# Sharing the one-hot construction of the table lookups between VectorE and ScalarE, with the input transposes and one table load moved earlier or later in the schedule

A Trainium2 kernel in raw Bass, reviewed for correctness before it was run.

## The reference

~~~python
import numpy as np
import jax
import jax.numpy as jnp
def _softmax(x, axis=-1):
    return jax.nn.softmax(x, axis=axis)
def _gelu(x):
    return jax.nn.gelu(x, approximate=True)
def _silu(x):
    return jax.nn.silu(x)
def _sigmoid(x):
    return jax.nn.sigmoid(x)
def _layernorm(x, axis=-1, eps=1e-05):
    m = jnp.mean(x, axis=axis, keepdims=True)
    v = jnp.var(x, axis=axis, keepdims=True)
    return (x - m) / jnp.sqrt(v + eps)
def _scatter_add(tgt, idx, src, axis=0):
    return tgt.at[idx].add(src)
def _segment_sum(src, seg, n):
    return jax.ops.segment_sum(src, seg, n)
kernel_name = 'mk_dlrm_tower_d1_rec_r8_993cc0'
def setup_inputs(seed: int=0):
    np.random.seed(seed)
    _w = jnp.asarray
    def _rec_inputs():
        import jax
        import jax.numpy as jnp
        _tk = jax.random.key(seed)
        ids = jnp.stack([jax.random.randint(jax.random.fold_in(_tk, 200 + f), (512,), 0, v, jnp.int32) for f, v in enumerate([1000, 1250, 125000, 1250, 1250, 1000, 12500, 1250, 12500, 12500, 12500, 1000, 1250, 1250, 1250, 12500, 1000, 1000, 1250, 1000, 1000, 1000, 1250, 12500, 12500, 1000])], axis=1)
        tbl_0 = 0.05 * jax.random.normal(jax.random.fold_in(_tk, 500 + 0), (1000, 128), jnp.float32)
        tbl_1 = 0.05 * jax.random.normal(jax.random.fold_in(_tk, 500 + 1), (1250, 128), jnp.float32)
        tbl_2 = 0.05 * jax.random.normal(jax.random.fold_in(_tk, 500 + 2), (125000, 128), jnp.float32)
        tbl_3 = 0.05 * jax.random.normal(jax.random.fold_in(_tk, 500 + 3), (1250, 128), jnp.float32)
        tbl_4 = 0.05 * jax.random.normal(jax.random.fold_in(_tk, 500 + 4), (1250, 128), jnp.float32)
        tbl_5 = 0.05 * jax.random.normal(jax.random.fold_in(_tk, 500 + 5), (1000, 128), jnp.float32)
        tbl_6 = 0.05 * jax.random.normal(jax.random.fold_in(_tk, 500 + 6), (12500, 128), jnp.float32)
        tbl_7 = 0.05 * jax.random.normal(jax.random.fold_in(_tk, 500 + 7), (1250, 128), jnp.float32)
        tbl_8 = 0.05 * jax.random.normal(jax.random.fold_in(_tk, 500 + 8), (12500, 128), jnp.float32)
        tbl_9 = 0.05 * jax.random.normal(jax.random.fold_in(_tk, 500 + 9), (12500, 128), jnp.float32)
        tbl_10 = 0.05 * jax.random.normal(jax.random.fold_in(_tk, 500 + 10), (12500, 128), jnp.float32)
        tbl_11 = 0.05 * jax.random.normal(jax.random.fold_in(_tk, 500 + 11), (1000, 128), jnp.float32)
        tbl_12 = 0.05 * jax.random.normal(jax.random.fold_in(_tk, 500 + 12), (1250, 128), jnp.float32)
        tbl_13 = 0.05 * jax.random.normal(jax.random.fold_in(_tk, 500 + 13), (1250, 128), jnp.float32)
        tbl_14 = 0.05 * jax.random.normal(jax.random.fold_in(_tk, 500 + 14), (1250, 128), jnp.float32)
        tbl_15 = 0.05 * jax.random.normal(jax.random.fold_in(_tk, 500 + 15), (12500, 128), jnp.float32)
        tbl_16 = 0.05 * jax.random.normal(jax.random.fold_in(_tk, 500 + 16), (1000, 128), jnp.float32)
        tbl_17 = 0.05 * jax.random.normal(jax.random.fold_in(_tk, 500 + 17), (1000, 128), jnp.float32)
        tbl_18 = 0.05 * jax.random.normal(jax.random.fold_in(_tk, 500 + 18), (1250, 128), jnp.float32)
        tbl_19 = 0.05 * jax.random.normal(jax.random.fold_in(_tk, 500 + 19), (1000, 128), jnp.float32)
        tbl_20 = 0.05 * jax.random.normal(jax.random.fold_in(_tk, 500 + 20), (1000, 128), jnp.float32)
        tbl_21 = 0.05 * jax.random.normal(jax.random.fold_in(_tk, 500 + 21), (1000, 128), jnp.float32)
        tbl_22 = 0.05 * jax.random.normal(jax.random.fold_in(_tk, 500 + 22), (1250, 128), jnp.float32)
        tbl_23 = 0.05 * jax.random.normal(jax.random.fold_in(_tk, 500 + 23), (12500, 128), jnp.float32)
        tbl_24 = 0.05 * jax.random.normal(jax.random.fold_in(_tk, 500 + 24), (12500, 128), jnp.float32)
        tbl_25 = 0.05 * jax.random.normal(jax.random.fold_in(_tk, 500 + 25), (1000, 128), jnp.float32)
        _rk = jax.random.fold_in(_tk, 7)
        r_dense_features = -0.000520686 + 1.00062 * jax.random.normal(jax.random.fold_in(_rk, 101), (512, 128), jnp.float32)
        W_top1 = 0.0405887 * jax.random.normal(jax.random.fold_in(_tk, 801), (607, 512), jnp.float32)
        W_top2 = 0.0441942 * jax.random.normal(jax.random.fold_in(_tk, 802), (512, 256), jnp.float32)
        W_top3 = 0.0625 * jax.random.normal(jax.random.fold_in(_tk, 803), (256, 1), jnp.float32)
        b_top1 = jnp.zeros((512,), jnp.float32)
        b_top2 = jnp.zeros((256,), jnp.float32)
        return (r_dense_features, ids, tbl_0, tbl_1, tbl_2, tbl_3, tbl_4, tbl_5, tbl_6, tbl_7, tbl_8, tbl_9, tbl_10, tbl_11, tbl_12, tbl_13, tbl_14, tbl_15, tbl_16, tbl_17, tbl_18, tbl_19, tbl_20, tbl_21, tbl_22, tbl_23, tbl_24, tbl_25, W_top1, b_top1, W_top2, b_top2, W_top3)
    r_dense_features, ids, tbl_0, tbl_1, tbl_2, tbl_3, tbl_4, tbl_5, tbl_6, tbl_7, tbl_8, tbl_9, tbl_10, tbl_11, tbl_12, tbl_13, tbl_14, tbl_15, tbl_16, tbl_17, tbl_18, tbl_19, tbl_20, tbl_21, tbl_22, tbl_23, tbl_24, tbl_25, W_top1, b_top1, W_top2, b_top2, W_top3 = _rec_inputs()
    def _L0_rec_setup():
        import jax, jax.numpy as jnp
        import numpy as np
        F = 26
        N = F + 1
        _TRIU_I, _TRIU_J = np.triu_indices(N, k=1)
        key = jax.random.key(seed)
        k1, k2 = jax.random.split(key)
        B, D = (2048, 128)
        dense_features = jax.random.normal(k1, (B, D), dtype=jnp.float32)
        sparse_features = jax.random.normal(k2, (B, F, D), dtype=jnp.float32)
        return {'dense_features': dense_features, 'sparse_features': sparse_features}
    _L0_rec_all = _L0_rec_setup()
    _L0_rec_in = {k: v for k, v in _L0_rec_all.items() if k in ()}
    del _L0_rec_all
    return {'r_dense_features': r_dense_features, 'ids': ids, 'tbl_0': tbl_0, 'tbl_1': tbl_1, 'tbl_2': tbl_2, 'tbl_3': tbl_3, 'tbl_4': tbl_4, 'tbl_5': tbl_5, 'tbl_6': tbl_6, 'tbl_7': tbl_7, 'tbl_8': tbl_8, 'tbl_9': tbl_9, 'tbl_10': tbl_10, 'tbl_11': tbl_11, 'tbl_12': tbl_12, 'tbl_13': tbl_13, 'tbl_14': tbl_14, 'tbl_15': tbl_15, 'tbl_16': tbl_16, 'tbl_17': tbl_17, 'tbl_18': tbl_18, 'tbl_19': tbl_19, 'tbl_20': tbl_20, 'tbl_21': tbl_21, 'tbl_22': tbl_22, 'tbl_23': tbl_23, 'tbl_24': tbl_24, 'tbl_25': tbl_25, 'W_top1': W_top1, 'b_top1': b_top1, 'W_top2': W_top2, 'b_top2': b_top2, 'W_top3': W_top3}
def reference(r_dense_features, ids, tbl_0, tbl_1, tbl_2, tbl_3, tbl_4, tbl_5, tbl_6, tbl_7, tbl_8, tbl_9, tbl_10, tbl_11, tbl_12, tbl_13, tbl_14, tbl_15, tbl_16, tbl_17, tbl_18, tbl_19, tbl_20, tbl_21, tbl_22, tbl_23, tbl_24, tbl_25, W_top1, b_top1, W_top2, b_top2, W_top3):
    import jax
    import jax.numpy as jnp
    def _L0_rec_ref(dense_features, sparse_features):
        import jax, jax.numpy as jnp
        import numpy as np
        F = 26
        N = F + 1
        _TRIU_I, _TRIU_J = np.triu_indices(N, k=1)
        combined = jnp.concatenate([dense_features[:, None, :], sparse_features], axis=1)
        interactions = jnp.einsum('bnd,bmd->bnm', combined, combined)
        interactions_flat = interactions[:, _TRIU_I, _TRIU_J]
        return jnp.concatenate([dense_features, interactions_flat], axis=1)
    e = jnp.stack([tbl_0[ids[:, 0]], tbl_1[ids[:, 1]], tbl_2[ids[:, 2]], tbl_3[ids[:, 3]], tbl_4[ids[:, 4]], tbl_5[ids[:, 5]], tbl_6[ids[:, 6]], tbl_7[ids[:, 7]], tbl_8[ids[:, 8]], tbl_9[ids[:, 9]], tbl_10[ids[:, 10]], tbl_11[ids[:, 11]], tbl_12[ids[:, 12]], tbl_13[ids[:, 13]], tbl_14[ids[:, 14]], tbl_15[ids[:, 15]], tbl_16[ids[:, 16]], tbl_17[ids[:, 17]], tbl_18[ids[:, 18]], tbl_19[ids[:, 19]], tbl_20[ids[:, 20]], tbl_21[ids[:, 21]], tbl_22[ids[:, 22]], tbl_23[ids[:, 23]], tbl_24[ids[:, 24]], tbl_25[ids[:, 25]]], axis=1)
    z = _L0_rec_ref(r_dense_features, e)
    z = z.reshape(z.shape[0], -1)
    h = jnp.concatenate([z, r_dense_features], axis=1)
    h = jnp.maximum(h @ W_top1 + b_top1, 0.0)
    h = jnp.maximum(h @ W_top2 + b_top2, 0.0)
    y = h @ W_top3
    return y
_drawn_inputs = setup_inputs
def setup_inputs(seed=0):
    import zlib
    import numpy as np
    out = dict(_drawn_inputs(seed))
    spreads = {'b_top1': (0.0, 0.1), 'b_top2': (0.0, 0.1)}
    factors = {}
    for name, (base, spread) in spreads.items():
        noise = np.random.default_rng([zlib.crc32(name.encode()), seed]).standard_normal(out[name].shape)
        drawn = base * np.exp(spread * noise) if base else spread * noise
        out[name] = jnp.asarray(drawn.astype(out[name].dtype))
    for name, factor in factors.items():
        out[name] = (out[name] * factor).astype(out[name].dtype)
    return out
~~~

## The kernel before

This version passed the check below.

~~~python
from contextlib import ExitStack
import concourse.bass as bass
from concourse import mybir
F32 = mybir.dt.float32
F32R = mybir.dt.float32r
I32 = mybir.dt.int32
ALU = mybir.AluOpType
ACT = mybir.ActivationFunctionType
P = 128
LOOKUP = [0, 16, 17, 19, 20, 21, 25]
BANK = 512
SLOTS = 32
PACK = P // SLOTS
NCH = 3
WARM = 14
def chunk_blocks(n_features):
    blocks, at = [], 0
    for c in range(0, n_features - 1, NCH):
        blocks.append((c, c + 1, at, n_features - 1 - c))
        at += n_features - 1 - c
    return blocks, at
def gather_groups(n_tables):
    groups = []
    for f in range(n_tables):
        if f in LOOKUP:
            continue
        if groups and groups[-1][-1] == f - 1 and len(groups[-1]) < BANK // P:
            groups[-1].append(f)
        else:
            groups.append([f])
    return sorted(groups, key=lambda g: -len(g))
def steps(tiles, groups, lookups, gram_banks, spread_banks):
    order = []
    for o in range(lookups):
        order.append(("lookup", 0, o))
        if 1 <= o <= groups:
            order.append(("group", 0, o - 1))
    order += [("group", 0, g) for g in range(lookups - 1, groups)]
    for t in range(tiles):
        last = t == tiles - 1
        if t and not last:
            order += [("layer2", t - 1, m) for m in range(2)]
        order += [("gram", t, q) for q in range(gram_banks // 2)]
        if t and not last:
            order.append(("layer3", t - 1, 0))
        order += [("gram", t, q) for q in range(gram_banks // 2, gram_banks)]
        if not last:
            order.append(("dense", t, 0))
        order += [("spread", t, b) for b in range(spread_banks)]
        if not last:
            order += [("group", t + 1, 0), ("group", t + 1, 1)]
        order += [("pairs", t, h) for h in range(2)]
        if not last:
            order.append(("group", t + 1, 2))
        order += [("layer1", t, h) for h in range(2)]
        if t + 1 < tiles - 1:
            order += [("group", t + 1, g) for g in range(3, groups)]
        elif not last:
            order += [("group", t + 1, g) for g in range(3, groups - 2)]
            order += [("layer2", t, m) for m in range(2)] + [("group", t + 1, groups - 2)]
            order += [("layer3", t, 0), ("dense", t + 1, 0), ("group", t + 1, groups - 1)]
    order += [("layer2", tiles - 1, m) for m in range(2)] + [("layer3", tiles - 1, 0)]
    return order
def build(nc, dense, ids, lookup_ids, tables, W1, W1_pairs, b1, W2, b2, W3, out):
    B, D = dense.shape
    NF = len(tables)
    N = NF + 1
    TILES = B // P
    PACKS = P // PACK
    PAIRS = N * (N - 1) // 2
    BLOCKS, CH = chunk_blocks(N)
    H1, H2 = W1.shape[1], W2.shape[1]
    K1, K2 = H1 // P, H2 // P
    GROUPS = gather_groups(NF)
    NG = len(GROUPS)
    GATHERED = [f for g in GROUPS for f in g]
    COL = {f: i for i, f in enumerate(GATHERED)}
    NL = len(LOOKUP)
    ROWS = tables[LOOKUP[0]].shape[0]
    RCH = -(-ROWS // P)
    RP = ROWS // RCH
    WORK = 4
    RING = 3
    CBANK = BANK // P
    GB = PACKS // CBANK
    BANKS_OF_BLOCKS = [[0, 7], [1, 6], [2, 5, 8], [3, 4]]
    STEPS = steps(TILES, NG, NL, GB, len(BANKS_OF_BLOCKS))
    COPIED_BY = {"gram": ["VA"] * GB, "spread": ["V", "A"] * 2, "pairs": ["V", "A"], "layer2": ["V", "A"],
                 "layer3": ["A"]}
    work = [(what, t, i) for what, t, i in STEPS if what in COPIED_BY]
    NC = K1 + K2 + K2
    assert N % NCH == 0 and CH <= P and K1 == 4 and RP * RCH == ROWS and PACKS == SLOTS and K2 == 2
    with ExitStack() as ctx:
        def sb(name, shape, dt):
            return ctx.enter_context(nc.sbuf_tensor(name, shape, dt))
        def banks(name, n):
            return [ctx.enter_context(nc.psum_tensor(f"{name}{i}", [P, BANK], F32)) for i in range(n)]
        def sem(name):
            return ctx.enter_context(nc.semaphore(name))
        ident = sb("ident", [P, P], F32)
        idx = sb("idx", [P, TILES, NF], I32)
        emb = sb("emb", [P, 2, len(GATHERED), D], F32)
        dense_sb = sb("dense_sb", [P, TILES, D], F32)
        xt = sb("xt", [P, B, SLOTS], F32)
        dense_t = sb("dense_t", [P, B], F32)
        rowid_i = sb("rowid_i", [P, RCH], I32)
        rowid = sb("rowid", [P, RCH], F32)
        want = sb("want", [RP, RING, B], I32)
        table = sb("table", [RP, RING, RCH * D], F32)
        part = [sb(f"part{k}", [RP, RING, RCH * D], F32R) for k in range(2)]
        hot = sb("hot", [RP, RING, RCH, B], F32R)
        gram = sb("gram", [P, N, PACKS], F32)
        z = sb("z", [NCH * PACKS, PACK, CH], F32)
        zt = sb("zt", [CH, NCH, P], F32)
        w1a = sb("w1a", [P, H1], F32)
        w1z = sb("w1z", [CH, NCH, H1], F32)
        w1d = sb("w1d", [P, H1], F32)
        w2 = sb("w2", [P, K1, H2], F32)
        small = sb("small", [NC, P], F32)
        cols = sb("cols", [P, NC], F32)
        h1 = sb("h1", [P, K1, P], F32)
        h2 = sb("h2", [P, K2, P], F32)
        y = sb("y", [1, B], F32)
        tr_ps = banks("tr_ps", 2)
        work_ps = banks("work_ps", WORK)
        mm_ps = banks("mm_ps", 2)
        b1_col, b2_col, w3_col = cols[:, 0:K1], cols[:, K1:K1 + K2], cols[:, K1 + K2:NC]
        s_idx = sem("s_idx")
        s_dense = sem("s_dense")
        s_small = sem("s_small")
        s_w1 = sem("s_w1")
        s_w1z = sem("s_w1z")
        s_w2 = sem("s_w2")
        s_out = sem("s_out")
        s_want = [sem(f"s_want{o}") for o in range(NL)]
        s_table = [sem(f"s_table{o}") for o in range(NL)]
        s_emb = [[sem(f"s_emb{t}_{g}") for g in range(NG)] for t in range(TILES)]
        s_zero = sem("s_zero")
        s_ident = sem("s_ident")
        s_iota = sem("s_iota")
        s_pad = sem("s_pad")
        s_rowid = sem("s_rowid")
        s_part0 = sem("s_part0")
        s_part1 = sem("s_part1")
        s_hot = sem("s_hot")
        s_w1sum = sem("s_w1sum")
        s_zero_col = sem("s_zero_col")
        s_look = sem("s_look")
        s_lcopy = sem("s_lcopy")
        s_tr = sem("s_tr")
        s_tra = sem("s_tra")
        s_work = sem("s_work")
        s_wv = sem("s_wv")
        s_wa = sem("s_wa")
        s_l1 = sem("s_l1")
        s_h1v = sem("s_h1v")
        s_h1a = sem("s_h1a")
        FIRST = 2
        def tr_use(t, g):
            return FIRST + t * NG + g
        def use(what, t, i):
            return work.index((what, t, i))
        def work_bank(what, t, i):
            return work_ps[use(what, t, i) % WORK]
        def copies(engine, u):
            return sum(engine in COPIED_BY[what][i] for what, _, i in work[:u + 1])
        def layer1_ps(m):
            return mm_ps[m // (K1 // 2)][:, m % (K1 // 2) * P:(m % (K1 // 2) + 1) * P]
        def gram_to_sb(copy, t, q, j):
            quad = slice(j * SLOTS, (j + 1) * SLOTS)
            src = work_bank("gram", t, q)[quad, :].rearrange("p (i n) -> p i n", i=CBANK)
            return copy(gram[quad, 0:N - 1, q * CBANK:(q + 1) * CBANK].rearrange("p c i -> p i c"),
                        src[:, :, j * (N - 1):(j + 1) * (N - 1)])
        def columns_to_z(copy, t, b):
            for i, block in enumerate(BANKS_OF_BLOCKS[b]):
                _, r, at, n = BLOCKS[block]
                src = work_bank("spread", t, b)[0:NCH * PACKS, i * P:(i + 1) * P].rearrange("p (j r) -> p j r", j=PACK)
                last = copy(z[:, :, at:at + n], src[:, :, r:r + n])
            return last
        def pairs_to_zt(copy, t, h):
            n = PACK // 2
            src = work_bank("pairs", t, h)[0:CH, 0:n * NCH * PACKS]
            return copy(zt[:].rearrange("p k (q j) -> p j k q", j=PACK)[:, h * n:(h + 1) * n],
                        src.rearrange("p (j k q) -> p j k q", j=n, k=NCH))
        block = ctx.enter_context(nc.Block())
        @block.sync
        def _(sp):
            sp.dma_start(idx[:], ids.rearrange("(t p) f -> p t f", p=P)).then_inc(s_idx, 16)
            full = RP // 16 * 16
            def load_table(o):
                if o >= RING:
                    sp.wait_ge(s_part1, o - RING + 1)
                sp.dma_start(want[:, o % RING, :], lookup_ids[o].partition_broadcast(RP)).then_inc(s_want[o], 16)
                rows = tables[LOOKUP[o]].rearrange("(p c) d -> p (c d)", c=RCH)
                sp.dma_start(table[0:full, o % RING, :], rows[0:full]).then_inc(s_table[o], 16)
                sp.dma_start(table[full:RP, o % RING, :], rows[full:RP]).then_inc(s_table[o], 16)
            load_table(0)
            sp.dma_start(dense_sb[:], dense.rearrange("(t p) d -> p t d", p=P)).then_inc(s_dense, 16)
            sp.dma_start(small[0:K1, :], b1.rearrange("(k p) -> k p", p=P)).then_inc(s_small, 16)
            sp.dma_start(small[K1:K1 + K2, :], b2.rearrange("(k p) -> k p", p=P)).then_inc(s_small, 16)
            sp.dma_start(small[K1 + K2:NC, :], W3.rearrange("(k p) o -> k (p o)", p=P)).then_inc(s_small, 16)
            for o in range(1, RING):
                load_table(o)
            sp.dma_start(w1a[:], W1[0:D, :]).then_inc(s_w1, 16)
            sp.dma_start(w1d[:], W1[D + PAIRS:2 * D + PAIRS, :]).then_inc(s_w1, 16)
            sp.dma_start(w1z[:], W1_pairs.rearrange("k p n -> p k n")).then_inc(s_w1z, 16)
            sp.dma_start(w2[:], W2.rearrange("(k p) n -> p k n", p=P)).then_inc(s_w2, 16)
            for o in range(RING, NL):
                load_table(o)
            sp.wait_ge(s_wa, copies("A", len(work) - 1))
            sp.dma_start(out.rearrange("b o -> o b"), y[:]).then_inc(s_out, 16)
            sp.wait_ge(s_out, 16)
        @block.gpsimd
        def _(pool):
            nc.gpsimd.memset(ident[:], 0.0).then_inc(s_zero, 1)
            nc.gpsimd.iota(rowid_i[:], pattern=[[1, RCH]], base=0, channel_multiplier=RCH).then_inc(s_iota, 1)
            pool.wait_ge(s_zero, 1)
            nc.gpsimd.affine_select(out=ident[:], in_=ident[:], compare_op=ALU.not_equal, fill=1.0, base=0,
                                    pattern=[[-1, P]], channel_multiplier=1).then_inc(s_ident, 1)
            pool.wait_ge(s_idx, 16)
            for t in range(TILES):
                for g, group in enumerate(GROUPS):
                    if t >= 2:
                        pool.wait_ge(s_tr, tr_use(t - 2, g) + 1)
                    for f in group:
                        nc.gpsimd.indirect_dma_start(
                            out=emb[:, t % 2, COL[f], :], out_offset=None, in_=tables[f],
                            in_offset=bass.IndirectOffsetOnAxis(ap=idx[:, t, f:f + 1], axis=0),
                        ).then_inc(s_emb[t][g], 16)
        @block.tensor
        def _(pe):
            def warm():
                pe.wait_ge(s_ident, 1)
                for _ in range(WARM):
                    nc.tensor.matmul(work_ps[0][:, 0:P], ident[:], ident[:], start=True, stop=True)
            def inputs():
                pe.wait_ge(s_dense, 16)
                for t in range(TILES):
                    last = nc.tensor.transpose(tr_ps[0][:, t * P:(t + 1) * P], dense_sb[:, t, :], ident[:])
                last.then_inc(s_tr, 1)
                pe.wait_ge(s_small, 48)
                nc.tensor.transpose(tr_ps[1][:, 0:NC], small[:], ident[0:NC, 0:NC]).then_inc(s_tr, 1)
            def lookup(o):
                if o >= 2:
                    pe.wait_ge(s_lcopy, o - 1)
                for k, made in enumerate((s_part0, s_part1)):
                    pe.wait_ge(made, o + 1)
                    for c in range(RCH):
                        if k == 0:
                            pe.wait_ge(s_hot, o * RCH + c + 1)
                        last = nc.tensor.matmul(mm_ps[o % 2][:, 0:B], part[k][:, o % RING, c * D:(c + 1) * D],
                                                hot[:, o % RING, c, :], start=(c == 0 and k == 0),
                                                stop=(c == RCH - 1 and k == 1))
                last.then_inc(s_look, 1)
            def group(t, g):
                u = tr_use(t, g)
                pe.wait_ge(s_emb[t][g], 16 * len(GROUPS[g]))
                pe.wait_ge(s_tra, u - 1)
                for i, f in enumerate(GROUPS[g]):
                    last = nc.tensor.transpose(tr_ps[u % 2][:, i * P:(i + 1) * P], emb[:, t % 2, COL[f], :],
                                               ident[:])
                last.then_inc(s_tr, 1)
            def bank_free(u):
                if u >= WORK:
                    pe.wait_ge(s_wv, copies("V", u - WORK))
                    pe.wait_ge(s_wa, copies("A", u - WORK))
            def gram_bank(t, q):
                if q == 0:
                    pe.wait_ge(s_tra, tr_use(t, NG - 1) + 1)
                    pe.wait_ge(s_lcopy, NL)
                    pe.wait_ge(s_pad, 1)
                bank_free(use("gram", t, q))
                for i in range(CBANK):
                    s = t * P + (q * CBANK + i) * PACK
                    dst = work_bank("gram", t, q)[:, i * P:i * P + PACK * (N - 1)]
                    last = nc.tensor.matmul(
                        dst.rearrange("p (s n) -> p s n", s=PACK),
                        xt[:, s:s + PACK, :].rearrange("p s n -> p (s n)"), xt[:, s:s + PACK, 0:N - 1],
                        start=True, stop=True)
                last.then_inc(s_work, 1)
            def spread(t, b):
                u = use("gram", t, GB - 1)
                pe.wait_ge(s_wv, copies("V", u))
                pe.wait_ge(s_wa, copies("A", u))
                pe.wait_ge(s_zero_col, 1)
                bank_free(use("spread", t, b))
                for i, block in enumerate(BANKS_OF_BLOCKS[b]):
                    c = BLOCKS[block][0]
                    last = nc.tensor.transpose(work_bank("spread", t, b)[0:NCH * PACKS, i * P:(i + 1) * P],
                                               gram[:, c:c + NCH, :].rearrange("p c q -> p (c q)"), ident[:])
                last.then_inc(s_work, 1)
            def pairs(t, h):
                u = use("spread", t, len(BANKS_OF_BLOCKS) - 1)
                pe.wait_ge(s_wv, copies("V", u))
                pe.wait_ge(s_wa, copies("A", u))
                bank_free(use("pairs", t, h))
                for i in range(PACK // 2):
                    at = i * NCH * PACKS
                    last = nc.tensor.transpose(work_bank("pairs", t, h)[0:CH, at:at + NCH * PACKS],
                                               z[:, h * PACK // 2 + i, :], ident[0:NCH * PACKS, 0:NCH * PACKS])
                last.then_inc(s_work, 1)
            def layer1_dense(t):
                if t == 0:
                    pe.wait_ge(s_w1sum, 1)
                    pe.wait_ge(s_lcopy, NL)
                else:
                    pe.wait_ge(s_h1v, 2 * t)
                    pe.wait_ge(s_h1a, 2 * t)
                for m in range(K1):
                    nc.tensor.matmul(layer1_ps(m), w1a[:, m * P:(m + 1) * P], dense_t[:, t * P:(t + 1) * P],
                                     start=(m % (K1 // 2) == 0), stop=False, skip_group_check=True)
            def layer1_pairs(t, h):
                if t == 0:
                    pe.wait_ge(s_w1z, 16)
                u = use("pairs", t, 1)
                pe.wait_ge(s_wv, copies("V", u))
                pe.wait_ge(s_wa, copies("A", u))
                for m in range(h * K1 // 2, (h + 1) * K1 // 2):
                    for k in range(NCH):
                        last = nc.tensor.matmul(layer1_ps(m), w1z[:, k, m * P:(m + 1) * P], zt[:, k, :],
                                                start=False, stop=(k == NCH - 1), skip_group_check=True)
                last.then_inc(s_l1, 1)
            def layer2(t):
                if t == 0:
                    pe.wait_ge(s_w2, 16)
                for m in range(K2):
                    bank_free(use("layer2", t, m))
                for k in range(K1):
                    pe.wait_ge(s_h1v if k < K1 // 2 else s_h1a, 2 * t + k % (K1 // 2) + 1)
                    for m in range(K2):
                        last = nc.tensor.matmul(work_bank("layer2", t, m)[:, 0:P], w2[:, k, m * P:(m + 1) * P],
                                                h1[:, k, :], start=(k == 0), stop=(k == K1 - 1))
                        if k == K1 - 1:
                            last.then_inc(s_work, 1)
            def layer3(t):
                u = use("layer2", t, K2 - 1)
                pe.wait_ge(s_wv, copies("V", u))
                pe.wait_ge(s_wa, copies("A", u))
                bank_free(use("layer3", t, 0))
                for k in range(K2):
                    last = nc.tensor.matmul(work_bank("layer3", t, 0)[0:1, 0:P], w3_col[:, k:k + 1], h2[:, k, :],
                                            start=(k == 0), stop=(k == K2 - 1))
                last.then_inc(s_work, 1)
            warm()
            inputs()
            for what, t, i in STEPS:
                if what == "lookup":
                    lookup(i)
                elif what == "group":
                    group(t, i)
                elif what == "gram":
                    gram_bank(t, i)
                elif what == "dense":
                    layer1_dense(t)
                elif what == "spread":
                    spread(t, i)
                elif what == "pairs":
                    pairs(t, i)
                elif what == "layer1":
                    layer1_pairs(t, i)
                elif what == "layer2" and i == 0:
                    layer2(t)
                elif what == "layer3":
                    layer3(t)
        @block.vector
        def _(dve):
            def rows():
                dve.wait_ge(s_iota, 1)
                nc.vector.tensor_copy(rowid[:], rowid_i[:]).then_inc(s_rowid, 1)
                dve.wait_ge(s_rowid, 1)
            def one_hot(o):
                dve.wait_ge(s_want[o], 16)
                for c in range(RCH):
                    nc.vector.tensor_scalar(hot[:, o % RING, c, :], want[:, o % RING, :], rowid[0:RP, c:c + 1], None,
                                            ALU.is_equal).then_inc(s_hot, 1)
            def build(o):
                if o >= RING:
                    dve.wait_ge(s_look, o - RING + 1)
                one_hot(o)
                dve.wait_ge(s_part0, o + 1)
                nc.vector.tensor_tensor(part[1][:, o % RING, :], table[:, o % RING, :],
                                        part[0][:, o % RING, :].bitcast(F32), ALU.subtract).then_inc(s_part1, 1)
            def gram_copy(t, q):
                dve.wait_ge(s_work, use("gram", t, q) + 1)
                for j in range(PACK // 2):
                    last = gram_to_sb(nc.vector.tensor_copy, t, q, j)
                last.then_inc(s_wv, 1)
            def spread_copy(t, b):
                dve.wait_ge(s_work, use("spread", t, b) + 1)
                columns_to_z(nc.vector.tensor_copy, t, b).then_inc(s_wv, 1)
            def pairs_copy(t):
                dve.wait_ge(s_work, use("pairs", t, 0) + 1)
                pairs_to_zt(nc.vector.tensor_copy, t, 0).then_inc(s_wv, 1)
            def w1_sum():
                dve.wait_ge(s_w1, 32)
                nc.vector.tensor_tensor(w1a[:], w1a[:], w1d[:], ALU.add).then_inc(s_w1sum, 1)
            def relu(out_, in_, bias):
                return nc.vector.tensor_scalar(out_, in_, bias, 0.0, ALU.add, ALU.max)
            def layer1_relu(t):
                if t == 0:
                    dve.wait_ge(s_tra, FIRST)
                dve.wait_ge(s_l1, 2 * t + 1)
                for m in range(K1 // 2):
                    relu(h1[:, m, :], layer1_ps(m), b1_col[:, m:m + 1]).then_inc(s_h1v, 1)
            def layer2_relu(t):
                dve.wait_ge(s_work, use("layer2", t, 0) + 1)
                relu(h2[:, 0, :], work_bank("layer2", t, 0)[:, 0:P], b2_col[:, 0:1]).then_inc(s_wv, 1)
            rows()
            nc.vector.memset(xt[:, :, N:SLOTS], 0.0).then_inc(s_pad, 1)
            build(0)
            build(1)
            nc.vector.memset(gram[:, N - 1, :], 0.0).then_inc(s_zero_col, 1)
            for what, t, i in STEPS:
                if what == "lookup" and i + 2 < NL:
                    build(i + 2)
                elif what == "lookup" and i == NL - 1:
                    w1_sum()
                elif what == "gram":
                    gram_copy(t, i)
                elif what == "spread" and i % 2 == 0:
                    spread_copy(t, i)
                elif what == "pairs" and i == 0:
                    pairs_copy(t)
                elif what == "layer1" and i == 0:
                    layer1_relu(t)
                elif what == "layer2" and i == 0:
                    layer2_relu(t)
        @block.scalar
        def _(act):
            def build(o):
                act.wait_ge(s_table[o], 32)
                if o >= RING:
                    act.wait_ge(s_look, o - RING + 1)
                nc.scalar.copy(part[0][:, o % RING, :], table[:, o % RING, :]).then_inc(s_part0, 1)
            def lookup_copy(o):
                act.wait_ge(s_look, o + 1)
                nc.scalar.copy(xt[:, :, LOOKUP[o] + 1], mm_ps[o % 2][:, 0:B]).then_inc(s_lcopy, 1)
            def group_copy(t, g):
                u = tr_use(t, g)
                n, f = len(GROUPS[g]), GROUPS[g][0] + 1
                act.wait_ge(s_tr, u + 1)
                nc.scalar.copy(xt[:, t * P:(t + 1) * P, f:f + n].rearrange("p s f -> p f s"),
                               tr_ps[u % 2][:, 0:n * P].rearrange("p (f s) -> p f s", f=n)).then_inc(s_tra, 1)
            def gram_copy(t, q):
                act.wait_ge(s_work, use("gram", t, q) + 1)
                for j in range(PACK // 2, PACK):
                    last = gram_to_sb(nc.scalar.copy, t, q, j)
                last.then_inc(s_wa, 1)
            def spread_copy(t, b):
                act.wait_ge(s_work, use("spread", t, b) + 1)
                columns_to_z(nc.scalar.copy, t, b).then_inc(s_wa, 1)
            def pairs_copy(t):
                act.wait_ge(s_work, use("pairs", t, 1) + 1)
                pairs_to_zt(nc.scalar.copy, t, 1).then_inc(s_wa, 1)
            def relu(out_, in_, bias):
                return nc.scalar.activation(out_, in_, ACT.Relu, bias=bias)
            def layer1_relu(t):
                act.wait_ge(s_l1, 2 * t + 2)
                for m in range(K1 // 2, K1):
                    relu(h1[:, m, :], layer1_ps(m), b1_col[:, m:m + 1]).then_inc(s_h1a, 1)
            def layer2_relu(t):
                act.wait_ge(s_work, use("layer2", t, 1) + 1)
                relu(h2[:, 1, :], work_bank("layer2", t, 1)[:, 0:P], b2_col[:, 1:2]).then_inc(s_wa, 1)
            def result(t):
                act.wait_ge(s_work, use("layer3", t, 0) + 1)
                nc.scalar.copy(y[0:1, t * P:(t + 1) * P], work_bank("layer3", t, 0)[0:1, 0:P]).then_inc(s_wa, 1)
            build(0)
            act.wait_ge(s_tr, 1)
            nc.scalar.copy(xt[:, :, 0], tr_ps[0][:, 0:B])
            nc.scalar.copy(dense_t[:], tr_ps[0][:, 0:B]).then_inc(s_tra, 1)
            build(1)
            act.wait_ge(s_tr, 2)
            nc.scalar.copy(cols[:], tr_ps[1][:, 0:NC]).then_inc(s_tra, 1)
            act.wait_ge(s_tra, 2)
            for what, t, i in STEPS:
                if what == "lookup":
                    if i + 2 < NL:
                        build(i + 2)
                    lookup_copy(i)
                elif what == "group":
                    group_copy(t, i)
                elif what == "gram":
                    gram_copy(t, i)
                elif what == "spread" and i % 2 == 1:
                    spread_copy(t, i)
                elif what == "pairs" and i == 1:
                    pairs_copy(t)
                elif what == "layer1" and i == 1:
                    layer1_relu(t)
                elif what == "layer2" and i == 1:
                    layer2_relu(t)
                elif what == "layer3":
                    result(t)
N_TABLES = 26
def kernel(**inputs):
    import numpy as np
    import concourse.bacc as bacc
    from concourse.bass_utils import run_bass_kernel_spmd
    nc = bacc.Bacc("TRN2", target_bir_lowering=False, num_devices=1)
    names = ["r_dense_features", "ids"] + [f"tbl_{f}" for f in range(N_TABLES)]
    names += ["W_top1", "b_top1", "W_top2", "b_top2", "W_top3"]
    arrays = {name: np.ascontiguousarray(inputs[name]) for name in names}
    arrays["lookup_ids"] = np.ascontiguousarray(arrays["ids"][:, LOOKUP].T)
    W1, D, N = arrays["W_top1"], arrays["r_dense_features"].shape[1], N_TABLES + 1
    blocks, rows = chunk_blocks(N)
    W1_pairs = np.zeros((NCH, rows, W1.shape[1]), W1.dtype)
    for q in range(NCH):
        for c0, r0, at, n in blocks:
            c = c0 + q
            first = D + c * N - c * (c + 1) // 2
            W1_pairs[q, at + c + 1 - r0:at + n] = W1[first:first + N - 1 - c]
    arrays["W1_pairs"] = W1_pairs
    aps = {name: nc.dram_tensor(f"in_{name}", a.shape, mybir.dt.from_np(a.dtype), kind="ExternalInput").ap()
           for name, a in arrays.items()}
    out = nc.dram_tensor("out", (arrays["ids"].shape[0], 1), F32, kind="ExternalOutput").ap()
    build(nc, aps["r_dense_features"], aps["ids"], aps["lookup_ids"],
          [aps[f"tbl_{f}"] for f in range(N_TABLES)],
          aps["W_top1"], aps["W1_pairs"], aps["b_top1"], aps["W_top2"], aps["b_top2"], aps["W_top3"], out)
    r = run_bass_kernel_spmd(nc, [{f"in_{name}": a for name, a in arrays.items()}], core_ids=[0])
    return r.results[0]["out"]
~~~

## The change

Seven 1000-row tables are looked up by one-hot matmuls, and VectorE used to build all eight one-hot chunks of each table. The change gives the last chunk to ScalarE, which computes Relu(1 - |id - row|) with an Abs and a Relu over a negated row-number column; VectorE uses the same column with an add and a compare to zero. The dense and bias transposes now follow the first lookup, so that they do not hold up the first table. The fourth table is loaded before the weights so the lookup pipeline stays fed.

~~~diff
--- before.py
+++ after.py
@@ -7,8 +7,9 @@
 ALU = mybir.AluOpType
 ACT = mybir.ActivationFunctionType
 P = 128
 LOOKUP = [0, 16, 17, 19, 20, 21, 25]
+ACT_CHUNKS = 1
 BANK = 512
 SLOTS = 32
 PACK = P // SLOTS
 NCH = 3
@@ -32,8 +33,10 @@
 def steps(tiles, groups, lookups, gram_banks, spread_banks):
     order = []
     for o in range(lookups):
         order.append(("lookup", 0, o))
+        if o == 0:
+            order.append(("inputs", 0, 0))
         if 1 <= o <= groups:
             order.append(("group", 0, o - 1))
     order += [("group", 0, g) for g in range(lookups - 1, groups)]
     for t in range(tiles):
@@ -77,8 +80,9 @@
     COL = {f: i for i, f in enumerate(GATHERED)}
     NL = len(LOOKUP)
     ROWS = tables[LOOKUP[0]].shape[0]
     RCH = -(-ROWS // P)
+    VCH = RCH - ACT_CHUNKS
     RP = ROWS // RCH
     WORK = 4
     RING = 3
     CBANK = BANK // P
@@ -102,10 +106,11 @@
         emb = sb("emb", [P, 2, len(GATHERED), D], F32)
         dense_sb = sb("dense_sb", [P, TILES, D], F32)
         xt = sb("xt", [P, B, SLOTS], F32)
         dense_t = sb("dense_t", [P, B], F32)
-        rowid_i = sb("rowid_i", [P, RCH], I32)
-        rowid = sb("rowid", [P, RCH], F32)
+        minus_row_i = sb("minus_row_i", [P, RCH], I32)
+        minus_row = sb("minus_row", [P, RCH], F32)
+        apart = sb("apart", [RP, B], F32)
         want = sb("want", [RP, RING, B], I32)
         table = sb("table", [RP, RING, RCH * D], F32)
         part = [sb(f"part{k}", [RP, RING, RCH * D], F32R) for k in range(2)]
         hot = sb("hot", [RP, RING, RCH, B], F32R)
@@ -142,8 +147,10 @@
         s_rowid = sem("s_rowid")
         s_part0 = sem("s_part0")
         s_part1 = sem("s_part1")
         s_hot = sem("s_hot")
+        s_hot_act = sem("s_hot_act")
+        s_apart = sem("s_apart")
         s_w1sum = sem("s_w1sum")
         s_zero_col = sem("s_zero_col")
         s_look = sem("s_look")
         s_lcopy = sem("s_lcopy")
@@ -189,8 +196,9 @@
             full = RP // 16 * 16
             def load_table(o):
                 if o >= RING:
                     sp.wait_ge(s_part1, o - RING + 1)
+                    sp.wait_ge(s_hot_act, (o - RING + 1) * ACT_CHUNKS)
                 sp.dma_start(want[:, o % RING, :], lookup_ids[o].partition_broadcast(RP)).then_inc(s_want[o], 16)
                 rows = tables[LOOKUP[o]].rearrange("(p c) d -> p (c d)", c=RCH)
                 sp.dma_start(table[0:full, o % RING, :], rows[0:full]).then_inc(s_table[o], 16)
                 sp.dma_start(table[full:RP, o % RING, :], rows[full:RP]).then_inc(s_table[o], 16)
@@ -198,23 +206,23 @@
             sp.dma_start(dense_sb[:], dense.rearrange("(t p) d -> p t d", p=P)).then_inc(s_dense, 16)
             sp.dma_start(small[0:K1, :], b1.rearrange("(k p) -> k p", p=P)).then_inc(s_small, 16)
             sp.dma_start(small[K1:K1 + K2, :], b2.rearrange("(k p) -> k p", p=P)).then_inc(s_small, 16)
             sp.dma_start(small[K1 + K2:NC, :], W3.rearrange("(k p) o -> k (p o)", p=P)).then_inc(s_small, 16)
-            for o in range(1, RING):
+            for o in range(1, RING + 1):
                 load_table(o)
             sp.dma_start(w1a[:], W1[0:D, :]).then_inc(s_w1, 16)
             sp.dma_start(w1d[:], W1[D + PAIRS:2 * D + PAIRS, :]).then_inc(s_w1, 16)
             sp.dma_start(w1z[:], W1_pairs.rearrange("k p n -> p k n")).then_inc(s_w1z, 16)
             sp.dma_start(w2[:], W2.rearrange("(k p) n -> p k n", p=P)).then_inc(s_w2, 16)
-            for o in range(RING, NL):
+            for o in range(RING + 1, NL):
                 load_table(o)
             sp.wait_ge(s_wa, copies("A", len(work) - 1))
             sp.dma_start(out.rearrange("b o -> o b"), y[:]).then_inc(s_out, 16)
             sp.wait_ge(s_out, 16)
         @block.gpsimd
         def _(pool):
             nc.gpsimd.memset(ident[:], 0.0).then_inc(s_zero, 1)
-            nc.gpsimd.iota(rowid_i[:], pattern=[[1, RCH]], base=0, channel_multiplier=RCH).then_inc(s_iota, 1)
+            nc.gpsimd.iota(minus_row_i[:], pattern=[[-1, RCH]], base=0, channel_multiplier=-RCH).then_inc(s_iota, 1)
             pool.wait_ge(s_zero, 1)
             nc.gpsimd.affine_select(out=ident[:], in_=ident[:], compare_op=ALU.not_equal, fill=1.0, base=0,
                                     pattern=[[-1, P]], channel_multiplier=1).then_inc(s_ident, 1)
             pool.wait_ge(s_idx, 16)
@@ -245,10 +253,12 @@
                     pe.wait_ge(s_lcopy, o - 1)
                 for k, made in enumerate((s_part0, s_part1)):
                     pe.wait_ge(made, o + 1)
                     for c in range(RCH):
-                        if k == 0:
-                            pe.wait_ge(s_hot, o * RCH + c + 1)
+                        if k == 0 and c < VCH:
+                            pe.wait_ge(s_hot, o * VCH + c + 1)
+                        elif k == 0:
+                            pe.wait_ge(s_hot_act, o * ACT_CHUNKS + c - VCH + 1)
                         last = nc.tensor.matmul(mm_ps[o % 2][:, 0:B], part[k][:, o % RING, c * D:(c + 1) * D],
                                                 hot[:, o % RING, c, :], start=(c == 0 and k == 0),
                                                 stop=(c == RCH - 1 and k == 1))
                 last.then_inc(s_look, 1)
@@ -341,12 +351,13 @@
                     last = nc.tensor.matmul(work_bank("layer3", t, 0)[0:1, 0:P], w3_col[:, k:k + 1], h2[:, k, :],
                                             start=(k == 0), stop=(k == K2 - 1))
                 last.then_inc(s_work, 1)
             warm()
-            inputs()
             for what, t, i in STEPS:
                 if what == "lookup":
                     lookup(i)
+                elif what == "inputs":
+                    inputs()
                 elif what == "group":
                     group(t, i)
                 elif what == "gram":
                     gram_bank(t, i)
@@ -365,14 +376,15 @@
         @block.vector
         def _(dve):
             def rows():
                 dve.wait_ge(s_iota, 1)
-                nc.vector.tensor_copy(rowid[:], rowid_i[:]).then_inc(s_rowid, 1)
+                nc.vector.tensor_copy(minus_row[:], minus_row_i[:]).then_inc(s_rowid, 1)
                 dve.wait_ge(s_rowid, 1)
             def one_hot(o):
                 dve.wait_ge(s_want[o], 16)
-                for c in range(RCH):
-                    nc.vector.tensor_scalar(hot[:, o % RING, c, :], want[:, o % RING, :], rowid[0:RP, c:c + 1], None,
+                for c in range(VCH):
+                    nc.vector.tensor_scalar(hot[:, o % RING, c, :], want[:, o % RING, :],
+                                            minus_row[0:RP, c:c + 1], 0.0, ALU.add,
                                             ALU.is_equal).then_inc(s_hot, 1)
             def build(o):
                 if o >= RING:
                     dve.wait_ge(s_look, o - RING + 1)
@@ -431,11 +443,30 @@
                 act.wait_ge(s_table[o], 32)
                 if o >= RING:
                     act.wait_ge(s_look, o - RING + 1)
                 nc.scalar.copy(part[0][:, o % RING, :], table[:, o % RING, :]).then_inc(s_part0, 1)
+                act.wait_ge(s_want[o], 16)
+                if o == 0:
+                    act.wait_ge(s_rowid, 1)
+                for c in range(VCH, RCH):
+                    done = o * ACT_CHUNKS + c - VCH
+                    if done:
+                        act.wait_ge(s_hot_act, done)
+                    nc.scalar.activation(apart[:], want[:, o % RING, :], ACT.Abs,
+                                         bias=minus_row[0:RP, c:c + 1]).then_inc(s_apart, 1)
+                    act.wait_ge(s_apart, done + 1)
+                    nc.scalar.activation(hot[:, o % RING, c, :], apart[:], ACT.Relu, bias=1.0,
+                                         scale=-1.0).then_inc(s_hot_act, 1)
             def lookup_copy(o):
                 act.wait_ge(s_look, o + 1)
                 nc.scalar.copy(xt[:, :, LOOKUP[o] + 1], mm_ps[o % 2][:, 0:B]).then_inc(s_lcopy, 1)
+            def inputs_copy():
+                act.wait_ge(s_tr, 1)
+                nc.scalar.copy(xt[:, :, 0], tr_ps[0][:, 0:B])
+                nc.scalar.copy(dense_t[:], tr_ps[0][:, 0:B]).then_inc(s_tra, 1)
+                act.wait_ge(s_tr, 2)
+                nc.scalar.copy(cols[:], tr_ps[1][:, 0:NC]).then_inc(s_tra, 1)
+                act.wait_ge(s_tra, 2)
             def group_copy(t, g):
                 u = tr_use(t, g)
                 n, f = len(GROUPS[g]), GROUPS[g][0] + 1
                 act.wait_ge(s_tr, u + 1)
@@ -464,20 +495,16 @@
             def result(t):
                 act.wait_ge(s_work, use("layer3", t, 0) + 1)
                 nc.scalar.copy(y[0:1, t * P:(t + 1) * P], work_bank("layer3", t, 0)[0:1, 0:P]).then_inc(s_wa, 1)
             build(0)
-            act.wait_ge(s_tr, 1)
-            nc.scalar.copy(xt[:, :, 0], tr_ps[0][:, 0:B])
-            nc.scalar.copy(dense_t[:], tr_ps[0][:, 0:B]).then_inc(s_tra, 1)
             build(1)
-            act.wait_ge(s_tr, 2)
-            nc.scalar.copy(cols[:], tr_ps[1][:, 0:NC]).then_inc(s_tra, 1)
-            act.wait_ge(s_tra, 2)
             for what, t, i in STEPS:
                 if what == "lookup":
                     if i + 2 < NL:
                         build(i + 2)
                     lookup_copy(i)
+                elif what == "inputs":
+                    inputs_copy()
                 elif what == "group":
                     group_copy(t, i)
                 elif what == "gram":
                     gram_copy(t, i)
~~~

## The check

The check is the build for the chip, then a run in the instruction-level simulator with its race detector on. The run must end, and the outputs must be finite and agree with the reference within bounds. The ways it can end:

A. it passes
B. a data race: two accesses to the same memory (SBUF, PSUM or DRAM) that nothing orders, a PSUM bank conflict among them
C. a semaphore race: a wait that different increments can meet, or an increment or clear that is not ordered with a wait and can change what the wait sees
D. deadlock or hang: instructions wait on each other for ever, whether the build finds the cycle, the simulator stops, or the run times out
E. NaN or inf turns up in an output or on the way
F. wrong values: finite, but they differ from the reference by more than the check allows
G. a read of memory that was never written or still holds another tile's data, or an access out of bounds
H. the build refuses the kernel: no space, an operand or instruction that the hardware rules do not allow, or a check of the builder such as low-precision accumulation
I. the chip stops the program with an error

## The review, before the run

Numbers used: ROWS=1000, RCH=8, RP=125, VCH=7, NL=7, RING=3, NG=6, B=512.

**`hot` (highest risk).** VectorE writes chunks 0–6 and ScalarE writes chunk 7.
- PE waits `s_hot >= o*VCH + c + 1`, which ends at 7(o+1), exactly VectorE's count after table o. For c=7 it waits `s_hot_act >= o + 1`, and ScalarE increments once per table. The k=1 pass reuses chunks already waited on.
- Slot reuse: both builders wait `s_look >= o-RING+1` before writing. ScalarE's wait stands before the `part[0]` copy, so it covers the later Relu too.

**`apart` (one buffer, seven trips).** Abs writes it and Relu reads it.
- RAW: `act.wait_ge(s_apart, done + 1)` with done=o matches one increment per table.
- WAR: `act.wait_ge(s_hot_act, done)` makes Abs of table o wait for Relu of table o-1.
- Both semaphores have a single producer, so no other increment can meet these waits.

**`want`.** It now has two readers.
- Load to read: ScalarE waits `s_want[o] >= 16`, with one semaphore per table.
- Refill: SP waits `s_part1 >= o-2`, after VectorE's compares, and `s_hot_act >= o-2`, after the Relu that itself waited for Abs. Both readers are covered.

**`table`.** The ScalarE copy is ordered before `s_part1` through VectorE's `s_part0` wait, as before.

**`minus_row`.** Chain: iota, `s_iota`, VectorE copy, `s_rowid`. ScalarE waits for `s_rowid` at o=0, and later trips follow in program order. Only partitions 0–124 are read, and all 128 are written.

**Moved inputs.** STEPS now begins lookup 0, inputs, lookup 1, group 0.
- PE's `s_tr` increments remain 1 and 2 before group u=2, so FIRST=2 still holds. ScalarE reaches `inputs_copy` before any `group_copy`, so `s_tra` also keeps its numbering.
- VectorE matches no branch for "inputs". `work` filters by COPIED_BY, so bank numbering is unchanged.
- Lookups use `mm_ps` and inputs use `tr_ps`, so the move creates no new bank sharing.

**Deadlock.**
- ScalarE runs build 0, 1, 2 and then `lookup_copy(0)`; none of these builds waits on `s_look`. PE's lookup 0 needs only the two builds of table 0.
- SP's `load_table(3)` waits for `s_part1 >= 1` and `s_hot_act >= 1`, both made from table 0. The dense and small loads are issued before that wait.
- The weights issued after it are not needed by table 0. `build(3)` needs `s_look >= 1`, already reached. Tables 4–6 advance the same way; no cycle.

**Values.** Iota gives -(8p+c), matching `"(p c) d -> p (c d)"`. For an integer difference, Relu(1-|d|) is exactly 1 at zero and 0 elsewhere; VectorE's `(id - row) == 0.0` agrees. Ids and rows below 1000 are exact in fp32, and 0 and 1 are exact in F32R. All of `hot` and `apart` is written before being read.

**Build legality.**
- SBUF: the listed tensors sum to 211,296 bytes per partition including 2,048 for `apart`. The Trainium skill's SBUF page gives 224 KiB less 16 KiB of descriptor scratch, or 212,992. About 1.7 KB remains, enough for a few constant columns.
- About 67 semaphores are used of the 256 on the core, of which some are reserved.
- Abs takes an int32 input and a [125,1] fp32 bias. The Trainium skill's ScalarE page describes scale and bias as immediates or per-partition operands, and lists abs and relu as filler in every table set.
- The F32R output from ScalarE was already in use for `part[0]`. The two-op `tensor_scalar` with a column and an immediate was already in use for relu.

**Least trust:** the new ScalarE pair, for its int32 Abs input and literal `bias=1.0`, together with the thin SBUF margin. These are acceptance questions for the builder; the ordering around the pair closes.

Chances: A 90%, B 2%, C 1%, D 1%, E 0.5%, F 1.5%, G 0.5%, H 3%, I 0.5%.

Forecast: A.

## The result

The version passed the check.

## An earlier try

An earlier version of this change failed with a data race:

~~~text
RaceCondition: Single-core race (core 0)
WRITE(apart) without proper synchronization with prior op READ(apart) which is Activation instruction #3, but this WRITE is only synchronized with Activation instructions through #2.
Prior Instruction I-1460 : ACT Activation wait:S[s_apart]>=1 out=[dt.float32r@hot_set+3584:[[12288, 125], [1, 512]]] in=[dt.float32@apart_set:[[512, 125], [1, 512]], 1, -1, 0] func=ActivationFunctionType.Relu  update:S[s_hot_act]++1
Current Instruction I-1464 : ACT Activation wait:S[s_want1]>=16 out=[dt.float32@apart_set:[[512, 125], [1, 512]]] in=[dt.int32@want_set+512:[[1536, 125], [1, 512]], dt.float32@minus_row_set+7:[[8, 125], [1, 1]], 1, 0] func=ActivationFunctionType.Abs  update:S[s_apart]++1
~~~

From that version to this one:

~~~diff
--- before.py
+++ after.py
@@ -448,9 +448,12 @@
                 if o == 0:
                     act.wait_ge(s_rowid, 1)
                 for c in range(VCH, RCH):
+                    done = o * ACT_CHUNKS + c - VCH
+                    if done:
+                        act.wait_ge(s_hot_act, done)
                     nc.scalar.activation(apart[:], want[:, o % RING, :], ACT.Abs,
                                          bias=minus_row[0:RP, c:c + 1]).then_inc(s_apart, 1)
-                    act.wait_ge(s_apart, o * ACT_CHUNKS + c - VCH + 1)
+                    act.wait_ge(s_apart, done + 1)
                     nc.scalar.activation(hot[:, o % RING, c, :], apart[:], ACT.Relu, bias=1.0,
                                          scale=-1.0).then_inc(s_hot_act, 1)
             def lookup_copy(o):
~~~

## Which parts matter

Each of these was run through the same check:

- the change without its part at lines 438 to 480 (from `def group_copy(t, g):`) of the kernel before: passed the check

## Why

**The scratch buffer `apart`.** It is one buffer used by all seven tables, and the earlier try decides this place. In `build`, Abs writes `apart` and Relu reads it.
- Write before read: `act.wait_ge(s_apart, done + 1)` with `done = o * ACT_CHUNKS + c - VCH`. With `ACT_CHUNKS = 1` and c = 7, `done` equals o.
- Read before next write: `if done:` followed by `act.wait_ge(s_hot_act, done)`. Abs of table o starts only after o Relus have completed.

The earlier try had only the first wait. The report names Abs with `wait:S[s_want1]>=16`, which is o = 1, writing `apart` while the Relu of `s_apart>=1`, which is o = 0, was not known to be finished. Both run on ScalarE, so the check does not take program order as completion. The `s_look` wait would not have helped: it applies only from o = 3, and `o - RING + 1` vouches for the Relu three tables back. The only repair between the two versions is the new wait, with `done` named for both uses.

**Refill of `want`.** ScalarE is a second reader of the slot. `sp.wait_ge(s_part1, o - RING + 1)` covers VectorE's compares. It also follows `s_part0`, but ScalarE raises `s_part0` before its Abs. The added `sp.wait_ge(s_hot_act, (o - RING + 1) * ACT_CHUNKS)` is therefore what orders the DMA after Abs. By the code, leaving it out would let the load of table 3 overwrite slot 0 under an unfinished Abs of table 0 (not run).

**Chunks of `hot`.** VectorE increments `s_hot` seven times per table, 49 in all. PE waits for `o * VCH + c + 1`, at most 6*7 + 7 = 49. Chunk 7 waits on `s_hot_act` for o + 1. Had the old stride `o * RCH` been kept, the last table would ask for up to 48 + 7 = 55 and never be served (not run). Reuse of a slot is ordered for both builders by their `s_look` waits.

**Moved input transposes.** PE reaches `inputs()` after `lookup(0)`, which needs only table 0's two builds, so nothing in lookup 0 waits for the inputs. `s_tr` and `s_tra` still take their first two counts before any group, so `FIRST = 2` holds.

The run with a part left out restores ScalarE's inline copies before and after `build(1)`, while PE keeps the transposes after lookup 0. It passed. Traced, ScalarE finishes `build(0)` and then waits for `s_tr`; PE completes lookup 0 on table 0's builds and raises `s_tr`. So ScalarE's half of the move is not needed for correctness.

**Load order.** `load_table(3)` now stands before the weight loads. Its waits need only table 0's `s_part1` and `s_hot_act`, which need no weights.

**Values.** `minus_row` holds -(8p + c), which matches `"(p c) d -> p (c d)"`. For an integer difference, Relu(1 - |d|) is 1 at zero and 0 elsewhere. The ids and rows lie below 1000, far under 2^24, which the Trainium skill's VectorE page gives as the bound for exact integers.

**Operands.** The earlier report prints the int32 Abs input and the Relu with `1, -1, 0` as operands. The build therefore accepted both instructions before the race stopped the run.

**Not settled.** The `want` wait and the load order were not tested separately. Nothing shows whether the change is faster.

## On a chip

The pass does not show whether Abs and Relu on the chip's activation tables give exactly 0 and 1 here; the Trainium skill's ScalarE page lists abs and relu with a budget of 1 ULP and makes no claim of exactness for these inputs. Nor does anything shown settle whether the race of the earlier try would corrupt `apart` on the chip; the TensorE and PSUM pages describe ScalarE's queue as strict FIFO but give no measurement of this write-after-read case.

## The review in hindsight

The forecast was right. The deciding step was the entry for `apart`: "WAR: `act.wait_ge(s_hot_act, done)` makes Abs of table o wait for Relu of table o-1." That is the one wait that separates this version from the earlier try, and the review treated same-engine reuse as needing a semaphore instead of leaning on program order. The `want` entry was equally exact, since it noticed that the slot now has two readers and matched each to its own wait.

The place of least trust was put elsewhere, on whether the builder would accept the int32 Abs and the literal `bias=1.0`. The earlier report shows both instructions reaching the simulator, with the bias printed as a plain 1. The reuse of the single-slot `apart` was where a version of this change did break, so it was the more fragile spot, although the review closed it correctly.

The entry on the moved inputs also agrees with the run that left ScalarE's half of the move out: the counts hold either way.

## What to carry to other kernels

When a loop gains a single-slot scratch buffer, look for two waits per trip: one from writer to reader, and one from the last reader back to the next writer. The earlier try had only the first and the race detector refused it, although both instructions ran on the same engine. A wait tied to a deeper ring, such as `o - RING + 1`, vouches for an older trip and does not stand in for the second.
